# Rework of the start of the expert layers and of the retention layer: which engine makes the first weight split, and the order of router split, second-half normalisation and mask clearing

A Trainium2 kernel in raw Bass, reviewed for correctness before it was run.

## The reference

~~~python
import numpy as np
import jax
import jax.numpy as jnp
def _softmax(x, axis=-1):
    return jax.nn.softmax(x, axis=axis)
def _gelu(x):
    return jax.nn.gelu(x, approximate=True)
def _silu(x):
    return jax.nn.silu(x)
def _sigmoid(x):
    return jax.nn.sigmoid(x)
def _layernorm(x, axis=-1, eps=1e-05):
    m = jnp.mean(x, axis=axis, keepdims=True)
    v = jnp.var(x, axis=axis, keepdims=True)
    return (x - m) / jnp.sqrt(v + eps)
def _scatter_add(tgt, idx, src, axis=0):
    return tgt.at[idx].add(src)
def _segment_sum(src, seg, n):
    return jax.ops.segment_sum(src, seg, n)
kernel_name = 'mk_seq_preln_d2_jaxref_r8_9b7748'
def setup_inputs(seed: int=0):
    np.random.seed(seed)
    _w = jnp.asarray
    def _L0_attn_setup():
        import jax, jax.numpy as jnp
        import numpy as np
        B, S, D = (2, 512, 256)
        H, DK, DV = (16, 128, 128)
        SEG = 64
        UPDATE = 'delta'
        CAUSAL = True
        key = jax.random.key(seed)
        ks = jax.random.split(key, 6)
        s = 0.02
        return {'x': jax.random.normal(ks[0], (B, S, D), jnp.float32), 'Wq': jax.random.normal(ks[1], (D, H * DK), jnp.float32) * s, 'Wk': jax.random.normal(ks[2], (D, H * DK), jnp.float32) * s, 'Wv': jax.random.normal(ks[3], (D, H * DV), jnp.float32) * s, 'Wo': jax.random.normal(ks[4], (H * DV, D), jnp.float32) * s, 'betas': jax.random.normal(ks[5], (1, H, 1, DV), jnp.float32)}
    _L0_attn_in = _L0_attn_setup()
    def _L0_ffn_setup():
        import jax, jax.numpy as jnp
        import numpy as np
        H = 256
        I = 176
        E = 16
        K = 2
        SI = I * 2
        def _swiglu(gu, inter):
            g, u = (gu[..., :inter], gu[..., inter:])
            return jax.nn.silu(g) * u
        key = jax.random.key(seed)
        ks = jax.random.split(key, 6)
        s = 0.02
        hidden_states = jax.random.normal(ks[0], (1, 128, H), dtype=jnp.float32)
        gate_w = jax.random.normal(ks[1], (E, H), dtype=jnp.float32) * s
        w_gate_up = jax.random.normal(ks[2], (E, H, 2 * I), dtype=jnp.float32) * s
        w_down = jax.random.normal(ks[3], (E, I, H), dtype=jnp.float32) * s
        shared_gate_up = jax.random.normal(ks[4], (H, 2 * SI), dtype=jnp.float32) * s
        shared_down = jax.random.normal(ks[5], (SI, H), dtype=jnp.float32) * s
        return {'hidden_states': hidden_states, 'gate_w': gate_w, 'w_gate_up': w_gate_up, 'w_down': w_down, 'shared_gate_up': shared_gate_up, 'shared_down': shared_down}
    _L0_ffn_in = _L0_ffn_setup()
    def _L1_attn_setup():
        import jax, jax.numpy as jnp
        import numpy as np
        HIDDEN = 256
        GAMMA = 0.96875
        SCALE_BASE = 64
        def _xpos(x, downscale=False):
            B, L, d = x.shape
            half = d // 2
            scale_vec = (jnp.arange(0, d, 2, dtype=jnp.float32) + 0.4 * d) / (1.4 * d)
            power = jnp.arange(L, dtype=jnp.float32) / SCALE_BASE
            scale = scale_vec[None, :] ** power[:, None]
            inv_freq = 1.0 / 10000.0 ** (jnp.arange(half, dtype=jnp.float32) / half)
            sinusoid = jnp.arange(L, dtype=jnp.float32)[:, None] * inv_freq[None, :]
            sin, cos = (jnp.sin(sinusoid), jnp.cos(sinusoid))
            if downscale:
                scale = 1.0 / scale
            sin_s = jnp.repeat(sin * scale, 2, axis=-1)
            cos_s = jnp.repeat(cos * scale, 2, axis=-1)
            x1 = x[..., 0::2]
            x2 = x[..., 1::2]
            rot = jnp.stack((-x2, x1), axis=-1).reshape(x.shape)
            return x * cos_s[None] + rot * sin_s[None]
        def _decay_matrix(L):
            n = jnp.arange(L)[:, None]
            m = jnp.arange(L)[None, :]
            mask = n >= m
            D = jnp.where(mask, GAMMA ** jnp.maximum(n - m, 0).astype(jnp.float32), 0.0)
            return D
        key = jax.random.key(seed)
        kx, kq, kk, kv = jax.random.split(key, 4)
        B, S, H = (4, 256, HIDDEN)
        X = jax.random.normal(kx, (B, S, H), dtype=jnp.float32)
        W_Q = jax.random.normal(kq, (H, H), dtype=jnp.float32) / H
        W_K = jax.random.normal(kk, (H, H), dtype=jnp.float32) / H
        W_V = jax.random.normal(kv, (H, H), dtype=jnp.float32) / H
        return {'X': X, 'W_Q': W_Q, 'W_K': W_K, 'W_V': W_V}
    _L1_attn_in = _L1_attn_setup()
    def _L1_ffn_setup():
        import jax, jax.numpy as jnp
        import numpy as np
        B, S, H, I, E = (2, 256, 256, 176, 8)
        TOP_K = 2
        key = jax.random.key(seed)
        k0, k1, k2, k3, k4 = jax.random.split(key, 5)
        scale = float(np.sqrt(2.0 / (H + I)))
        return {'hidden_states': jax.random.normal(k0, (B, S, H), dtype=jnp.float32), 'router_w': jax.random.normal(k1, (E, H), dtype=jnp.float32) * H ** (-0.5), 'gate_w': jax.random.normal(k2, (E, I, H), dtype=jnp.float32) * scale, 'up_w': jax.random.normal(k3, (E, I, H), dtype=jnp.float32) * scale, 'down_w': jax.random.normal(k4, (E, H, I), dtype=jnp.float32) * scale}
    _L1_ffn_in = _L1_ffn_setup()
    _d = {'L0_attn_x': _L0_attn_in['x'], 'L0_attn_Wq': _L0_attn_in['Wq'], 'L0_attn_Wk': _L0_attn_in['Wk'], 'L0_attn_Wv': _L0_attn_in['Wv'], 'L0_attn_Wo': _L0_attn_in['Wo'], 'L0_attn_betas': _L0_attn_in['betas'], 'L0_ffn_gate_w': _L0_ffn_in['gate_w'], 'L0_ffn_w_gate_up': _L0_ffn_in['w_gate_up'], 'L0_ffn_w_down': _L0_ffn_in['w_down'], 'L0_ffn_shared_gate_up': _L0_ffn_in['shared_gate_up'], 'L0_ffn_shared_down': _L0_ffn_in['shared_down'], 'L1_attn_W_Q': _L1_attn_in['W_Q'], 'L1_attn_W_K': _L1_attn_in['W_K'], 'L1_attn_W_V': _L1_attn_in['W_V'], 'L1_ffn_router_w': _L1_ffn_in['router_w'], 'L1_ffn_gate_w': _L1_ffn_in['gate_w'], 'L1_ffn_up_w': _L1_ffn_in['up_w'], 'L1_ffn_down_w': _L1_ffn_in['down_w']}
    _x0 = _d['L0_attn_x']
    _d['L0_attn_x'] = jax.random.normal(jax.random.fold_in(jax.random.key(seed), 1), (1, 1024, 256), dtype=_x0.dtype)
    del _x0
    return _d
def reference(L0_attn_x, L0_attn_Wq, L0_attn_Wk, L0_attn_Wv, L0_attn_Wo, L0_attn_betas, L0_ffn_gate_w, L0_ffn_w_gate_up, L0_ffn_w_down, L0_ffn_shared_gate_up, L0_ffn_shared_down, L1_attn_W_Q, L1_attn_W_K, L1_attn_W_V, L1_ffn_router_w, L1_ffn_gate_w, L1_ffn_up_w, L1_ffn_down_w):
    def _L0_attn_ref(x, Wq, Wk, Wv, Wo, betas):
        import jax, jax.numpy as jnp
        import numpy as np
        B, S, D = (2, 512, 256)
        H, DK, DV = (16, 128, 128)
        SEG = 64
        UPDATE = 'delta'
        CAUSAL = True
        Bsz, seq, _ = x.shape
        nseg = seq // SEG
        q = (x @ Wq).reshape(Bsz, seq, H, DK).transpose(0, 2, 1, 3)
        k = (x @ Wk).reshape(Bsz, seq, H, DK).transpose(0, 2, 1, 3)
        v = (x @ Wv).reshape(Bsz, seq, H, DV).transpose(0, 2, 1, 3)
        qs = q.reshape(Bsz, H, nseg, SEG, DK).transpose(2, 0, 1, 3, 4)
        ks_ = k.reshape(Bsz, H, nseg, SEG, DK).transpose(2, 0, 1, 3, 4)
        vs = v.reshape(Bsz, H, nseg, SEG, DV).transpose(2, 0, 1, 3, 4)
        causal_mask = jnp.tril(jnp.ones((SEG, SEG), bool))
        scale = DK ** 0.5
        beta = jax.nn.sigmoid(betas)
        def step(carry, seg):
            mem, z = carry
            qq, kk, vv = seg
            sigma_q = jax.nn.elu(qq) + 1.0
            scores = jnp.einsum('bhsk,bhtk->bhst', qq, kk) / scale
            if CAUSAL:
                scores = jnp.where(causal_mask, scores, -jnp.inf)
            att_dot = jax.nn.softmax(scores, axis=-1) @ vv
            att_mem = sigma_q @ mem / (sigma_q @ z)
            sigma_k = jax.nn.elu(kk) + 1.0
            if UPDATE == 'linear':
                mem_new = mem + jnp.einsum('bhsk,bhsv->bhkv', sigma_k, vv)
            else:
                delta = vv - sigma_k @ mem / (sigma_k @ z)
                mem_new = mem + jnp.einsum('bhsk,bhsv->bhkv', sigma_k, delta)
            z_new = z + sigma_k.sum(axis=-2, keepdims=True).transpose(0, 1, 3, 2)
            att = beta * att_mem + (1.0 - beta) * att_dot
            out = att.reshape(Bsz, SEG, H * DV) @ Wo
            return ((mem_new, z_new), out)
        mem0 = jnp.zeros((Bsz, H, DK, DV), x.dtype)
        z0 = jnp.ones((Bsz, H, DK, 1), x.dtype) / DK
        _, outs = jax.lax.scan(step, (mem0, z0), (qs, ks_, vs))
        return outs.transpose(1, 0, 2, 3).reshape(Bsz, seq, D)
    def _L0_ffn_ref(hidden_states, gate_w, w_gate_up, w_down, shared_gate_up, shared_down):
        import jax, jax.numpy as jnp
        import numpy as np
        H = 256
        I = 176
        E = 16
        K = 2
        SI = I * 2
        def _swiglu(gu, inter):
            g, u = (gu[..., :inter], gu[..., inter:])
            return jax.nn.silu(g) * u
        orig_shape = hidden_states.shape
        x = hidden_states.reshape(-1, H)
        logits = jnp.einsum('th,eh->te', x, gate_w)
        scores = jax.nn.softmax(logits, axis=-1)
        topk_w, topk_idx = jax.lax.top_k(scores, K)
        combine = jnp.sum(jax.nn.one_hot(topk_idx, E, dtype=x.dtype) * topk_w[..., None], axis=1)
        gu = jnp.einsum('th,ehj->etj', x, w_gate_up)
        h = _swiglu(gu, I)
        y = jnp.einsum('eti,eih,te->th', h, w_down, combine)
        gu_s = x @ shared_gate_up
        y = y + _swiglu(gu_s, SI) @ shared_down
        return y.reshape(orig_shape)
    def _L1_attn_ref(X, W_Q, W_K, W_V):
        import jax, jax.numpy as jnp
        import numpy as np
        HIDDEN = 256
        GAMMA = 0.96875
        SCALE_BASE = 64
        def _xpos(x, downscale=False):
            B, L, d = x.shape
            half = d // 2
            scale_vec = (jnp.arange(0, d, 2, dtype=jnp.float32) + 0.4 * d) / (1.4 * d)
            power = jnp.arange(L, dtype=jnp.float32) / SCALE_BASE
            scale = scale_vec[None, :] ** power[:, None]
            inv_freq = 1.0 / 10000.0 ** (jnp.arange(half, dtype=jnp.float32) / half)
            sinusoid = jnp.arange(L, dtype=jnp.float32)[:, None] * inv_freq[None, :]
            sin, cos = (jnp.sin(sinusoid), jnp.cos(sinusoid))
            if downscale:
                scale = 1.0 / scale
            sin_s = jnp.repeat(sin * scale, 2, axis=-1)
            cos_s = jnp.repeat(cos * scale, 2, axis=-1)
            x1 = x[..., 0::2]
            x2 = x[..., 1::2]
            rot = jnp.stack((-x2, x1), axis=-1).reshape(x.shape)
            return x * cos_s[None] + rot * sin_s[None]
        def _decay_matrix(L):
            n = jnp.arange(L)[:, None]
            m = jnp.arange(L)[None, :]
            mask = n >= m
            D = jnp.where(mask, GAMMA ** jnp.maximum(n - m, 0).astype(jnp.float32), 0.0)
            return D
        B, S, H = X.shape
        Q = _xpos(X @ W_Q)
        K = _xpos(X @ W_K, downscale=True)
        V = X @ W_V
        D = _decay_matrix(S)
        att = jnp.einsum('bnh,bmh->bnm', Q, K) * D[None]
        return att @ V
    def _L1_ffn_ref(hidden_states, router_w, gate_w, up_w, down_w):
        import jax, jax.numpy as jnp
        import numpy as np
        B, S, H, I, E = (2, 256, 256, 176, 8)
        TOP_K = 2
        b, s, h = hidden_states.shape
        e = router_w.shape[0]
        x = hidden_states.reshape(-1, h)
        logits = jnp.einsum('th,eh->te', x, router_w)
        top_vals, top_idx = jax.lax.top_k(logits, TOP_K)
        top_w = jax.nn.softmax(top_vals, axis=-1)
        expert = top_idx[:, 0]
        weight = top_w[:, 0]
        gate = jnp.einsum('th,eih->eti', x, gate_w)
        up = jnp.einsum('th,eih->eti', x, up_w)
        act = jax.nn.silu(gate) * up
        out_e = jnp.einsum('eti,ehi->eth', act, down_w)
        combine = jax.nn.one_hot(expert, e, dtype=x.dtype) * weight[:, None]
        out = jnp.einsum('eth,te->th', out_e, combine)
        return out.reshape(b, s, h)
    x = L0_attn_x
    x = x + _L0_attn_ref(_layernorm(x, axis=-1), L0_attn_Wq, L0_attn_Wk, L0_attn_Wv, L0_attn_Wo, L0_attn_betas)
    x = x + _L0_ffn_ref(_layernorm(x, axis=-1), L0_ffn_gate_w, L0_ffn_w_gate_up, L0_ffn_w_down, L0_ffn_shared_gate_up, L0_ffn_shared_down)
    x = x + _L1_attn_ref(_layernorm(x, axis=-1), L1_attn_W_Q, L1_attn_W_K, L1_attn_W_V)
    x = x + _L1_ffn_ref(_layernorm(x, axis=-1), L1_ffn_router_w, L1_ffn_gate_w, L1_ffn_up_w, L1_ffn_down_w)
    return x
_drawn_inputs = setup_inputs
def setup_inputs(seed=0):
    import zlib
    import numpy as np
    out = dict(_drawn_inputs(seed))
    spreads = {}
    factors = {'L0_attn_Wq': 3.739,
     'L0_attn_Wk': 3.565,
     'L0_ffn_gate_w': 3.831,
     'L0_ffn_w_gate_up': 4.658,
     'L0_ffn_w_down': 3.663}
    for name, (base, spread) in spreads.items():
        noise = np.random.default_rng([zlib.crc32(name.encode()), seed]).standard_normal(out[name].shape)
        drawn = base * np.exp(spread * noise) if base else spread * noise
        out[name] = jnp.asarray(drawn.astype(out[name].dtype))
    for name, factor in factors.items():
        out[name] = (out[name] * factor).astype(out[name].dtype)
    return out
~~~

## The kernel before

This version passed the check below.

Parts that the change does not touch are left out, as marked.

~~~python
from contextlib import ExitStack
import concourse.bass as bass
from concourse import mybir
F32 = mybir.dt.float32
F32R = mybir.dt.float32r
BF16 = mybir.dt.bfloat16
ALU = mybir.AluOpType
ACT = mybir.ActivationFunctionType
AX = mybir.AxisListType
P = 128
T = 1024
D = 256
NT = T // P
KD = D // P
HALF = T // 2
TPH = NT // 2
EPS = 1e-5
H, DK, SEG = 16, 128, 64
NSEG = T // SEG
HQ = 4
NQ = H // HQ
GROUP = 2
MC = DK + 1
SCORE_SCALE = float(1.0 / DK ** 0.5)
GAMMA, SCALE_BASE = 0.96875, 64
INTER = 176
E0, E1 = 16, 8
SHARED = 2 * INTER
LARGE = 1e30
def fr(ap):
    return ap.bitcast(F32)
class Norm:
    def __init__(self, nc, ctx, x, ident):
        def sb(name, shape, dt=F32):
            return ctx.enter_context(nc.sbuf_tensor(name, shape, dt))
        def sem(name):
            return ctx.enter_context(nc.semaphore(name))
# ... lines 38 to 47 left out
    def set_power(self, pool):
        pool.memset(self.power[:, :], -0.5).then_inc(self.power_set, 1)
        pool.wait_ge(self.power_set, 1)
    def invert(self, pool, n, half):
        tiles = slice(half * TPH, (half + 1) * TPH)
        pool.wait_ge(self.var_eps_done, 2 * n + half + 1)
        pool.tensor_tensor(self.rstd[:, tiles], self.var_eps[:, tiles], self.power[:, tiles], ALU.pow)\
            .then_inc(self.rstd_done, 1)
    def statistics(self, dve, n, half):
        tiles = range(half * TPH, (half + 1) * TPH)
# ... lines 58 to 66 left out
    def normalise(self, dve, n, half):
        dve.wait_ge(self.rstd_done, 2 * n + half + 1)
        for j in range(half * TPH, (half + 1) * TPH):
            dve.tensor_scalar(self.xn[n][:, j, :], self.x[:, j, :], self.mean_var[:, j, 0:1],
                              self.rstd[:, j:j + 1], ALU.subtract, ALU.mult).then_inc(self.xn_done, 1)
    def turn(self, pe, n, half, banks):
        for k in range(KD):
# ... lines 74 to 94 left out
class Carried:
    def __init__(self, nc, ctx):
        def sem(name):
            return ctx.enter_context(nc.semaphore(name))
        self.space = ctx.enter_context(nc.sbuf_tensor("carried", [P, HQ, T], F32))
# ... lines 100 to 103 left out
        self.y_out = ctx.enter_context(nc.sbuf_tensor("out_rows", [P, D], F32))
# ... lines 105 to 109 left out
class ExpertTiles:
    def __init__(self, experts, weights, shared):
        n_tiles = experts * INTER // P
        self.weights, self.shared = weights, shared
# ... lines 114 to 118 left out
        self.par_of = [(q - nb) % 2 for q in range(nb)]
    def load(self, sp, stage, tile, loaded):
        kind, j, rows = tile
        w = self.weights
# ... lines 123 to 129 left out
        for i, src in ((0, gate), (1, up)):
            dst = stage[:, i, :].rearrange("p (k n) -> p k n", k=KD)[:, :, 0:rows]
            sp.dma_start(dst, src.rearrange("(k p) n -> p k n", p=P)).then_inc(loaded, 16)
        sp.dma_start(stage[0:rows, 2, :], down).then_inc(loaded, 16)
    def load_first(self, sp, carried):
        for q in range(2):
            self.load(sp, carried.tiles[self.par_of[q]], self.before[q], carried.tile_loaded[q])
def split3(pe, out, stationary, moving, first, last, **kw):
    (sh, sl), (mh, ml) = stationary, moving
    pe.matmul(out, sh, mh, start=first, stop=False, **kw)
    pe.matmul(out, sh, ml, start=False, stop=False, **kw)
    return pe.matmul(out, sl, mh, start=False, stop=last, **kw)
def delta_attention(nc, outer, norm, carried, x, ident, ident_ready, scratch, x_in, Wq, Wk, Wv, Wo, betas, mask_in,
                    next_tiles):
    with ExitStack() as ctx:
        def sb(name, shape, dt=F32):
            return ctx.enter_context(nc.sbuf_tensor(name, shape, dt))
        def sem(name):
            return outer.enter_context(nc.semaphore(name))
        def bank(name):
            return ctx.enter_context(nc.psum_tensor(name, [P, HALF], F32))
        A = [bank(f"ahead{i}") for i in range(2)]
        L = [bank(f"local{i}") for i in range(2)]
        KQ = [bank(f"readings{g}") for g in range(2)]
        MM = [bank(f"memory{g}") for g in range(2)]
# ... lines 155 to 206 left out
        STAGES, STEPS = 2 * NQ, NSEG // 2
        PROJECT_AT = {0: [0], 1: [1], 2: [2], 3: [3], 4: [4], 5: [5], 6: [6], 7: [7], 8: [8], 9: [9, 10], 10: [11]}
        SIGMA_K_AT = {11: [0, 1], 12: [2], 14: [3]}
        SIGMA_K_BANK = (0, 1, 0, 0)
        OUT_AT = {12: range(0, 3), 13: range(3, 8), 14: range(8, 10), 15: range(10, 16)}
        READINGS_AT = {1: 0, 3: 1, 4: 2, 5: 3}
        READINGS_BANK = (1, 1, 0, 1)
# ... lines 214 to 220 left out
        with nc.Block() as block:
            @block.sync
            def _(sp):
                x_tiles = x_in.rearrange("a (t p) n -> p (a t) n", p=P)
                for t in range(2):
                    sp.dma_start(x[:, t * TPH:(t + 1) * TPH, :], x_tiles[:, t * TPH:(t + 1) * TPH, :])\
                      .then_inc(x_loaded[t], 16)
                sp.dma_start(w_staged[:, :, :], w_cols(Wq, 0)).then_inc(w_loaded, 16)
                sp.dma_start(mask[:, :], mask_in).then_inc(mask_loaded, 16)
                sp.dma_start(beta_t[:, :], betas).then_inc(beta_loaded, 16)
                def load_weights(w, turn, splits):
                    sp.wait_ge(low_done, splits)
                    sp.dma_start(w_staged[:, :, :], w_cols(w, turn)).then_inc(w_loaded, 16)
                def store_out(it, half, n):
                    tokens = scratch.rearrange("(b s q h m) d -> b s q h m d", b=2, s=STEPS, h=HQ, m=4)
# ... lines 236 to 243 left out
                load_weights(Wk, 0, 4)
                def turn(it, first, last):
                    load_weights(Wv, it, 6 * it + 5)
                    if not first:
# ... lines 248 to 258 left out
                sp.wait_ge(sigma_ready, 8 * STAGES)
                sp.dma_start(x[:, 0:TPH, :], x_tiles[:, 0:TPH, :]).then_inc(carried.x_reloaded[0], 16)
                sp.wait_ge(sc_ready, 2 * STAGES)
                next_tiles.load_first(sp, carried)
                sp.wait_ge(bt_ready, 4 * STAGES)
                sp.dma_start(x[:, TPH:NT, :], x_tiles[:, TPH:NT, :]).then_inc(carried.x_reloaded[1], 16)
                store_out(NQ - 1, 0, STAGES - 2)
                sp.wait_ge(y_stored, 64 * (STAGES - 1))
                sp.dma_start(y_in, scratch.rearrange("(t p) d -> p t d", p=P)[:, 0:TPH, :])\
                  .then_inc(carried.y_loaded[0], 16)
                store_out(NQ - 1, 1, STAGES - 1)
            @block.gpsimd
            def _(pool):
                pool.memset(ones[:, :], 1.0).then_inc(consts_set, 1)
                pool.memset(ones_row[:, :], 1.0).then_inc(consts_set, 1)
                pool.memset(seed_row[:, :], 0.0).then_inc(consts_set, 1)
# ... lines 275 to 280 left out
                one = ones[:, 0:1].unsqueeze(2).to_broadcast([P, KD, HQ * DK])
                def split(i, n, start=None, first=False):
                    if start is not None:
                        pool.wait_ge(start_loaded[start], 16)
                        w_stage = at_start[start]
                    else:
                        pool.wait_ge(w_loaded, 16 if first else 16 * n - 32)
                        w_stage = w_staged
                    pool.tensor_tensor(w_high[i][:, :, :], w_stage[:, :, :], one, ALU.mult).then_inc(high_done, 1)
                    pool.wait_ge(high_done, n)
                    pool.tensor_tensor(w_low[i][:, :, :], w_stage[:, :, :], fr(w_high[i][:, :, :]),
                                       ALU.subtract).then_inc(low_done, 1)
# ... lines 293 to 306 left out
                def probabilities(n, before=True):
# ... lines 308 to 310 left out
                    for par in range(2):
                        rows = slice(par * SEG, (par + 1) * SEG)
                        pool.tensor_tensor(probs[rows, :, par * SEG:(par + 1) * SEG], sm[rows, :, :],
                                           rs[rows, :].unsqueeze(2).to_broadcast([SEG, NT, SEG]), ALU.mult)\
                            .then_inc(p_ready, 1)
                def stage(n, first=False, value_weights=True, key_weights=True):
                    if value_weights:
                        pool.wait_ge(low_done, 3 * n + 5)
# ... lines 319 to 350 left out
            def _(pe):
# ... lines 352 to 429 left out
                def project_out(half, part):
                    rows = att[:, half, :, :].rearrange("p h t -> p (h t)")
                    for i in part:
                        last = pe.matmul(A[1][:, 0:D], rows[:, i::H], wo[:, i, :], start=(i == 0), stop=(i == H - 1))
                        if i == H - 1:
                            last.then_inc(wo_ready, 1)
                def slot(it, half, m, first, last):
                    n = 2 * it + half
                    ahead, behind = not (last and half), not (first and not half)
# ... lines 439 to 483 left out
                    if behind and m in OUT_AT:
# ... lines 485 to 490 left out
                        project_out(1 - half, OUT_AT[m])
                def turn(it, first, last):
                    for half in range(2):
                        n = 2 * it + half
# ... lines 495 to 533 left out
            def _(act):
# ... lines 535 to 538 left out
                def copy_projection(n, half, u):
                    act.wait_ge(proj_ready, 12 * n + u + 1)
                    if u < 8:
# ... lines 542 to 544 left out
                        act.activation((qT, kT)[u // 4][:, u % 4, half * HALF:(half + 1) * HALF], A[u % 2][:, :],
                                       ACT.Copy).then_inc(qk_copied, 1)
                    else:
                        act.activation(v[:, half * TPH + u - 8, :], A[u % 2][:, :], ACT.Copy).then_inc(v_copied, 1)
                def copy_sigma_k(n, half, h):
                    act.wait_ge(skt_ready, 4 * n + h + 1)
# ... lines 551 to 553 left out
                def copy_memory(it, g, n):
                    act.wait_ge(upd_ready[g], 16 * it + n + 1)
                    act.activation(mz[g][:, :, :], MM[g][:, 0:GROUP * MC].rearrange("p (h c) -> p h c", h=GROUP),
                                   ACT.Copy).then_inc(mem_copied[g], 1)
                def scale_reading(it, g, s):
                    half, pair, par = s // STEPS, s % STEPS // 2, s % 2
# ... lines 560 to 568 left out
                def copy_probs(n, pp):
                    for hh in range(2):
                        act.wait_ge(pT_ready, 4 * n + 2 * pp + hh + 1)
                        act.activation(pTs[hh][:, :], L[hh][:, :], ACT.Copy).then_inc(pTs_ready, 1)
                def scale_local(n, half, pp):
                    for hh in range(2):
                        h = GROUP * pp + hh
                        act.wait_ge(bt_ready, 4 * n + h + 1)
                        act.activation(att[:, half, h, :], L[hh][:, :], ACT.Copy, scale=one_less_q[:, h:h + 1])\
                           .then_inc(bt_copied, 1)
                def copy_out(n, first=False):
                    if not first:
                        act.wait_ge(y_stored, 64 * n)
                    act.wait_ge(wo_ready, n + 1)
                    act.activation(y_out[:, :], A[1][:, 0:D], ACT.Copy).then_inc(y_copied, 1)
                def slot(it, half, m, first, last):
                    n = 2 * it + half
                    if not (last and half):
# ... lines 587 to 596 left out
                    if m in (11, 15):
                        if m == 11 and not half:
                            act.wait_ge(beta_q_set, it + 1)
                        scale_local(n, half, (m - 11) // 4)
                def turn(it, first, last):
                    for half in range(2):
                        for at in range(STEPS):
# ... lines 604 to 622 left out
            def _(dve):
# ... lines 624 to 634 left out
                dve.wait_ge(beta_step, 2)
                dve.tensor_scalar(one_less_beta[:, :], beta[:, :], -1.0, 1.0, ALU.mult, ALU.add).then_inc(beta_step, 1)
                def sigma(n, half, u):
                    i, h = u // 4, u % 4
# ... lines 639 to 689 left out
                def set_beta(it):
                    dve.tensor_scalar(beta_q[:, :], beta[:, bass.ts(it, HQ)], 1.0, None, ALU.mult)
                    dve.tensor_scalar(one_less_q[:, :], one_less_beta[:, bass.ts(it, HQ)], 1.0, None, ALU.mult)\
                       .then_inc(beta_q_set, 1)
                def slot(it, half, m, first, last):
                    n = 2 * it + half
                    ahead, behind = not (last and half), not (first and not half)
# ... lines 697 to 706 left out
                    if m == 7 and not half:
                        set_beta(it)
                def turn(it, first, last):
                    for half in range(2):
                        dve.wait_ge(v_copied, 8 * it + 4 * half + 4)
# ... lines 712 to 726 left out
                norm.normalise(dve, 1, 0)
def add_out(dve, carried, x, half):
    tiles = slice(half * TPH, (half + 1) * TPH)
    dve.wait_ge(carried.x_reloaded[half], 16)
    dve.wait_ge(carried.y_loaded[half], 16)
    dve.tensor_tensor(x[:, tiles, :], x[:, tiles, :], carried.y_in, ALU.add).then_inc(carried.x_added, 1)
    dve.wait_ge(carried.x_added, half + 1)
def experts_layer(nc, outer, norm, carried, x, ident, ident_ready, tag, experts, w, tiles, scratch=None, next_w=None,
                  out=None):
    with ExitStack() as ctx:
        def sb(name, shape, dt=F32):
            return ctx.enter_context(nc.sbuf_tensor(f"{name}_{tag}", shape, dt))
        def sem(name):
            return outer.enter_context(nc.semaphore(f"{name}_{tag}"))
        def bank(name):
            return ctx.enter_context(nc.psum_tensor(f"{name}_{tag}", [P, HALF], F32))
        E = experts
# ... lines 744 to 752 left out
        G, U, C, R = bank("gate"), bank("up"), bank("weights"), bank("routing")
# ... lines 754 to 787 left out
        N = 1 if shared else 3
        with nc.Block() as block:
            @block.sync
            def _(sp):
                if shared:
                    sp.wait_ge(carried.y_stored, 64 * 2 * NQ)
                    sp.dma_start(carried.y_in, scratch.rearrange("(t p) d -> p t d", p=P)[:, TPH:NT, :])\
                      .then_inc(carried.y_loaded[1], 16)
                sp.dma_start(router[:, :, :], w["router"].rearrange("(k p) e -> p k e", p=P))\
                  .then_inc(router_loaded, 16)
                sp.dma_start(rank[:, :], w["rank"]).then_inc(rank_loaded, 16)
                sp.dma_start(spread32[:, :], w["spread"]).then_inc(spread_loaded, 16)
                if shared:
                    for i in range(3):
                        sp.dma_start(carried.retention_w[i], next_w[i].rearrange("(k p) n -> p k n", p=P))\
                          .then_inc(carried.retention_w_loaded[i], 16)
                for q in range(2, nb):
                    sp.wait_ge(split_done, q - 1)
                    tiles.load(sp, stage[par_of[q]], before[q], loaded[par_of[q]])
                with sp.Fori(0, turns) as i:
                    for a in range(2):
                        sp.wait_ge(split_done, 2 * i + nb + a - 1)
                        tiles.load(sp, stage[a], ("expert", 2 * i + peeled + a, P), loaded[a])
                if out is not None:
                    for half in range(2):
                        at = slice(half * TPH, (half + 1) * TPH)
                        sp.wait_ge(added, 2 * half + 2)
                        sp.dma_start(out.rearrange("a (t p) n -> p (a t) n", p=P)[:, at, :], x[:, at, :])\
                          .then_inc(stored, 16)
                    sp.wait_ge(stored, 32)
            @block.gpsimd
            def _(pool):
                pool.memset(ones[:, :], 1.0).then_inc(pool_step, 1)
                pool.memset(parts[:, :, :], 0.0).then_inc(pool_step, 1)
                pool.wait_ge(pool_step, 2)
                def split(par, n):
                    pool.tensor_tensor(w_high[par][:, :, :], stage[par][:, :, :],
                                       ones[:, 0:1].unsqueeze(2).to_broadcast([P, 3, D]), ALU.mult)\
                        .then_inc(high_done, 1)
                    pool.wait_ge(high_done, n)
                    pool.tensor_tensor(w_low[par][:, :, :], stage[par][:, :, :], fr(w_high[par][:, :, :]),
                                       ALU.subtract).then_inc(split_done, 1)
                def norm_and_router():
                    norm.invert(pool, N, 1)
                    pool.wait_ge(norm.rstd_done, 2 * N + 2)
                    pool.wait_ge(router_loaded, 16)
                    pool.tensor_tensor(router_high[:, :, :], router[:, :, :],
                                       ones[:, 0:1].unsqueeze(2).to_broadcast([P, KD, E]), ALU.mult)\
                        .then_inc(pool_step, 1)
                    pool.wait_ge(pool_step, 3)
                    pool.tensor_tensor(router_low[:, :, :], router[:, :, :], fr(router_high[:, :, :]),
                                       ALU.subtract).then_inc(router_split, 1)
                    pool.wait_ge(router_split, 1)
                for q in range(2):
                    pool.wait_ge(carried.tile_loaded[q], 48 if shared else 96)
                    split(par_of[q], q + 1)
                    if q == (1 if shared else 0):
                        pool.wait_ge(split_done, q + 1)
                        norm_and_router()
                seen = [0, 0]
                for q in range(2, nb):
                    par = par_of[q]
                    seen[par] += 1
                    pool.wait_ge(loaded[par], 48 * seen[par])
                    pool.wait_ge(down_done, max(n for n in range(2 * nb) if order[n][0] == q - 2) + 1)
                    split(par, q + 1)
                with pool.Fori(0, turns) as i:
                    for a in range(2):
                        pool.wait_ge(loaded[a], 48 * i + 48 * par_count[a] + 48)
                        pool.wait_ge(down_done, 4 * i + 2 * (nb + a) - 2)
                        split(a, 2 * i + nb + a + 1)
                if out is None:
                    norm.invert(pool, N + 1, 0)
            def rows_of(q):
                return before[q][2] if q < nb else P
            @block.tensor
            def _(pe):
                pe.wait_ge(ident_ready, 2)
                norm.turn(pe, N, 0, acc)
                norm.wait_split(pe, N, 0)
                def logits(half):
                    if half == 0:
                        pe.wait_ge(router_split, 1)
# ... lines 871 to 875 left out
                def turn_logits():
# ... lines 877 to 879 left out
                    last.then_inc(l_ready, 1)
                def gate_up(n, half, par, rows, first=False):
                    cols = slice(half * HALF, (half + 1) * HALF)
                    for i, b in ((0, G), (1, U)):
# ... lines 884 to 893 left out
                def weights(n, j, half, again=True):
                    if again:
                        pe.wait_ge(h_done, n - 1 - shared_units)
                    pe.matmul((C, R)[half][:, :], spread[:, bass.ts(j, P)], combT[:, half * HALF:(half + 1) * HALF],
                              start=True, stop=True).then_inc(c_ready, 1)
                def down(n, half, buf, par, rows, first=False):
                    pe.wait_ge(hl_done, n + 1)
                    d = (w_high[par][0:rows, 2, :], w_low[par][0:rows, 2, :])
# ... lines 902 to 907 left out
                def turn_combine():
                    pe.wait_ge(comb_ready, 1)
                    for half in range(2):
                        for t in range(TPH):
                            j = half * TPH + t
                            last = pe.transpose((R, C)[half][:, t * P:(t + 1) * P], parts[:, j, :], ident[:, :])
                        last.then_inc(cT_ready, 1)
                    pe.wait_ge(combT_ready, 2)
                    pe.wait_ge(spread_ready, 1)
                def peeled_weights(n):
                    q, half = order[n]
                    if before[q][0] == "expert":
                        weights(n, before[q][1], half, n - 2 >= shared_units)
                def peeled_down(n):
                    q, half = order[n]
                    down(n, half, n % 2, par_of[q], before[q][2], q == 0)
                for n in range(2 * nb):
                    q, half = order[n]
                    pe.wait_ge(split_done, q + 1)
                    gate_up(n, half, par_of[q], before[q][2], n == 0)
                    if n == (1 if shared else 0):
                        logits(0)
                        if shared:
                            peeled_down(0)
                        norm.turn(pe, N, 1, acc)
                        norm.wait_split(pe, N, 1)
                        logits(1)
                        continue
                    if n == (2 if shared else 1):
                        turn_logits()
                    if n == with_routing:
                        turn_combine()
                        if not shared:
                            peeled_weights(0)
                            for m in range(1, n + 1):
                                peeled_weights(m)
                                peeled_down(m - 1)
                            continue
                    if n > with_routing:
                        peeled_weights(n)
                    if n and (shared or n > with_routing):
                        peeled_down(n - 1)
                with pe.Fori(0, turns) as i:
                    for a in range(2):
                        for half in range(2):
                            n = 4 * i + 2 * (nb + a) + half
                            if half == 0:
                                pe.wait_ge(split_done, 2 * i + nb + a + 1)
                            gate_up(n, half, a, P)
                            weights(n, 2 * i + peeled + a, half)
                            down(n - 1, 1 - half, 1 - half, a if half else 1 - a, P)
                down(2 * total - 1, 1, 1, 1, P)
            @block.scalar
            def _(act):
                norm.high(act, N, 0, acc)
                def logits():
                    for half in range(2):
                        act.wait_ge(lT_ready, half + 1)
                        act.activation(logitsT[:, half * HALF:(half + 1) * HALF], (R, C)[half][0:E, :], ACT.Copy)\
                           .then_inc(lT_copied, 1)
                def route_exp():
                    act.wait_ge(to_exp, 1)
                    if shared:
                        act.activation(s[:, :, :], s[:, :, :], ACT.Exp).then_inc(exp_done, 1)
                    else:
                        act.activation(best_share[:, :], second_less_best[:, :], ACT.Exp).then_inc(exp_done, 1)
                def silu(n, half, rows):
                    act.wait_ge(g_ready, n + 1)
                    act.activation(sg[half][0:rows, :], G[0:rows, :], ACT.Silu).then_inc(silu_done, 1)
                def high(n, half, rows, again=True, weighted=True):
                    if weighted:
                        act.wait_ge(h_done, n + 1 - shared_units)
                    else:
                        act.wait_ge(h1_done, n + 1)
                    if again:
                        act.wait_ge(down_done, n - 1)
                    act.activation(h_high[half][0:rows, :], ht[half][0:rows, :], ACT.Copy).then_inc(hh_done, 1)
                for n in range(2 * nb):
                    silu(n, n % 2, rows_of(n // 2))
# ... lines 987 to 991 left out
                    if n == with_routing - 1:
                        act.wait_ge(spread_loaded, 16)
                        act.activation(spread[:, :], spread32[:, :], ACT.Copy).then_inc(spread_ready, 1)
                    if n == with_routing:
                        for half in range(2):
# ... lines 997 to 1009 left out
            def _(dve):
                steps = [0]
                def step(ins):
                    steps[0] += 1
                    ins.then_inc(route, 1)
                    dve.wait_ge(route, steps[0])
                def wide(a):
                    return a[:, :].unsqueeze(2).to_broadcast([P, NT, E])
                def first_max(src, mx, key, out):
                    step(dve.tensor_reduce(mx[:, :], src[:, :, :], AX.X, ALU.max))
                    step(dve.tensor_tensor(eq[:, :, :], src[:, :, :], wide(mx), ALU.is_equal))
                    step(dve.tensor_tensor(eq[:, :, :], eq[:, :, :],
                                           rank[:, :].unsqueeze(1).to_broadcast([P, NT, E]), ALU.mult))
                    step(dve.tensor_reduce(key[:, :], eq[:, :, :], AX.X, ALU.max))
                    step(dve.tensor_tensor(out[:, :, :], eq[:, :, :], wide(key), ALU.is_equal))
                def parts_of_combine():
                    step(dve.tensor_copy(c_part[0][:, :, :], comb[:, :, :]))
                    step(dve.tensor_tensor(c_rest[:, :, :], comb[:, :, :], c_part[0][:, :, :], ALU.subtract))
                    step(dve.tensor_copy(c_part[1][:, :, :], c_rest[:, :, :]))
                    dve.wait_ge(pool_step, 2)
                    dve.tensor_copy(parts[:, :, 0:E], c_part[0][:, :, :])
                    dve.tensor_copy(parts[:, :, 32:32 + E], c_part[1][:, :, :])
                    dve.tensor_tensor(parts[:, :, 64:64 + E], c_rest[:, :, :], c_part[1][:, :, :], ALU.subtract)\
                       .then_inc(comb_ready, 1)
                def without_best():
                    step(dve.scalar_tensor_tensor(out=s2[:, :, :], in0=best[0][:, :, :], scalar=-LARGE, in1=s[:, :, :],
                                                  op0=ALU.mult, op1=ALU.add))
                def softmax_to_exp():
                    step(dve.tensor_reduce(m[0][:, :], s[:, :, :], AX.X, ALU.max))
                    dve.tensor_tensor(s[:, :, :], s[:, :, :], wide(m[0]), ALU.subtract).then_inc(to_exp, 1)
                def softmax():
                    dve.wait_ge(exp_done, 1)
                    step(dve.tensor_reduce(m[1][:, :], s[:, :, :], AX.X, ALU.add))
                    step(dve.reciprocal(m[2][:, :], m[1][:, :]))
                    step(dve.tensor_tensor(s[:, :, :], s[:, :, :], wide(m[2]), ALU.mult))
                def gate(n, half, rows):
                    dve.wait_ge(u_ready, n + 1)
                    dve.wait_ge(silu_done, n + 1)
                    dve.tensor_tensor(ht[half][0:rows, :], sg[half][0:rows, :], U[0:rows, :], ALU.mult)\
                       .then_inc(h1_done, 1)
                def weigh(n, half):
                    dve.wait_ge(h1_done, n + 1)
                    dve.wait_ge(c_ready, n + 1 - shared_units)
                    dve.tensor_tensor(ht[half][:, :], ht[half][:, :], (C, R)[half][:, :], ALU.mult).then_inc(h_done, 1)
                def low(n, half, rows):
                    dve.wait_ge(hh_done, n + 1)
# ... lines 1056 to 1125 left out
def retention(nc, outer, norm, carried, x, ident, ident_ready, tables, decay_in, next_tiles):
    with ExitStack() as ctx:
        def sb(name, shape, dt=F32):
            return ctx.enter_context(nc.sbuf_tensor(f"{name}_r", shape, dt))
        def sem(name):
            return outer.enter_context(nc.semaphore(f"{name}_r"))
        B = [ctx.enter_context(nc.psum_tensor(f"bank{i}_r", [P, HALF], F32)) for i in range(8)]
# ... lines 1133 to 1150 left out
        s_ready, att_done, out_ready, added = sem("scores_ready"), sem("att_done"), sem("out_ready"), sem("added")
        units = [(0, 0), (1, 0), (0, 1), (1, 1)]
        unit_banks = [(B[4], B[5]), (B[6], B[7]), (B[0], B[1]), (B[2], B[3])]
        chunks = [(i, c, min(HALF, T - c)) for i in range(NT) for c in range(i * P, T, HALF)]
        chunks_to = [sum(1 for c in chunks if c[0] <= i) for i in range(NT)]
        with nc.Block() as block:
            @block.sync
            def _(sp):
                for i, t in enumerate(tables):
                    sp.dma_start(cos_sin[:, i, :], t).then_inc(tables_loaded, 16)
                sp.dma_start(decay[:, :], decay_in).then_inc(decay_loaded, 16)
                next_tiles.load_first(sp, carried)
            @block.gpsimd
            def _(pool):
                pool.memset(ones[:, :], 1.0).then_inc(ones_set, 1)
                pool.wait_ge(ones_set, 1)
                for i in range(3):
                    pool.wait_ge(w_loaded[i], 16)
                    pool.tensor_tensor(w_high[i][:, :, :], w_stage[i][:, :, :],
                                       ones[:, 0:1].unsqueeze(2).to_broadcast([P, KD, D]), ALU.mult)\
                        .then_inc(high_done, 1)
                    pool.wait_ge(high_done, i + 1)
                    pool.tensor_tensor(w_low[i][:, :, :], w_stage[i][:, :, :], fr(w_high[i][:, :, :]),
                                       ALU.subtract).then_inc(w_split, 1)
                    if i == 0:
                        pool.wait_ge(w_split, 1)
                        norm.invert(pool, 2, 1)
                        pool.wait_ge(norm.rstd_done, 6)
                for u in range(4):
                    if u >= 2:
                        pool.wait_ge(qk_split, u - 1)
                    for part, op in ((0, ALU.subtract), (1, ALU.add)):
                        pool.wait_ge(prod_done, 2 * u + part + 1)
                        pool.tensor_tensor(turned[u % 2][:, part, :], prod[u % 2][:, 2 * part, :],
                                           prod[u % 2][:, 2 * part + 1, :], op).then_inc(turn_done, 1)
                norm.invert(pool, 3, 0)
            @block.tensor
            def _(pe):
                pe.wait_ge(ident_ready, 2)
# ... lines 1190 to 1226 left out
                                          (qk_high[1][:, k, i * P:(i + 1) * P], qk_low[1][:, k, i * P:(i + 1) * P]),
                                          (qk_high[0][:, k, c:c + w], qk_low[0][:, k, c:c + w]), k == 0, k == KD - 1)
                        last.then_inc(s_ready, 1)
                def output(i):
                    pe.wait_ge(v_copied, 4)
                    pe.wait_ge(att_done, chunks_to[i])
                    for j in range(i, NT):
                        last = pe.matmul(B[4 + j // 2][:, j % 2 * D:(j % 2 + 1) * D], att[i][:, (j - i) * P:(j - i + 1) * P],
                                         v[:, i, :], start=(i == 0 and j % 2 == 0), stop=True, skip_group_check=True)
                        if j == i and i % 2:
                            last.then_inc(out_ready, 1)
                scores(0)
                for i in range(NT):
                    if i < NT - 1:
                        scores(i + 1)
                    output(i)
            @block.scalar
            def _(act):
                for half in range(2):
                    norm.high(act, 2, half, B[0:4])
                def high(u):
                    qk, half = units[u]
                    act.wait_ge(turn_done, 2 * u + 2)
                    act.activation(qk_high[qk][:, :, half * HALF:(half + 1) * HALF], turned[u % 2][:, :, :], ACT.Copy)\
                       .then_inc(qk_high_done, 1)
                def copy_v(b):
                    act.wait_ge(v_ready, 2 * b + 2)
                    act.activation(v[:, 2 * b:2 * b + 2, :], B[4 + b][:, :].rearrange("p (t d) -> p t d", t=2), ACT.Copy)\
                       .then_inc(v_copied, 1)
                high(0)
                high(1)
                copy_v(0)
                copy_v(1)
                high(2)
                copy_v(2)
                copy_v(3)
                high(3)
            @block.vector
            def _(dve):
# ... lines 1266 to 1271 left out
                def products(u):
# ... lines 1273 to 1279 left out
                    for part, (a, b) in enumerate(((even, odd), (odd, even))):
                        dve.tensor_tensor(prod[u % 2][:, 2 * part, :], a[:, :], cos, ALU.mult)
                        dve.tensor_tensor(prod[u % 2][:, 2 * part + 1, :], b[:, :], sin, ALU.mult).then_inc(prod_done, 1)
                def low(u):
                    qk, half = units[u]
# ... lines 1285 to 1309 left out
def build(nc, ins, out):
    with ExitStack() as outer:
        x = outer.enter_context(nc.sbuf_tensor("x", [P, NT, D], F32))
        ident = outer.enter_context(nc.sbuf_tensor("ident", [P, P], F32))
        ident_ready = outer.enter_context(nc.semaphore("ident_ready"))
# ... lines 1315 to 1322 left out
        scratch = nc.dram_tensor("attention_out", (T, D), F32).ap()
# ... lines 1324 to 1339 left out
def shape_constants(np):
# ... lines 1341 to 1350 left out
    for n, e in ((0, E0), (1, E1)):
        tables[f"rank{n}"] = np.tile(e - np.arange(e), (P, 1))
# ... lines 1353 to 1374 left out
def kernel(**inputs):
# ... lines 1376 to 1381 left out
    ins = {n: nc.dram_tensor(n, a.shape, F32, kind="ExternalInput").ap() for n, a in arrays.items()}
    out = nc.dram_tensor("out", (1, T, D), F32, kind="ExternalOutput").ap()
# ... lines 1384 to 1387 left out
~~~

## The change

The change shortens the start-up of three phases. ScalarE, idle at that point, rounds the first weight tile (first retention matrix) to its high part, so GpSimd only has to subtract to get the low part. The clearing of `parts` moves off the front of the GpSimd queue, and the router split goes ahead of the second-half normalisation in the shared layer. In the other layer TensorE turns the second half before computing the first half's logits.

~~~diff
--- before.py
+++ after.py
@@ -817,34 +817,41 @@
                     sp.wait_ge(stored, 32)
             @block.gpsimd
             def _(pool):
                 pool.memset(ones[:, :], 1.0).then_inc(pool_step, 1)
-                pool.memset(parts[:, :, :], 0.0).then_inc(pool_step, 1)
-                pool.wait_ge(pool_step, 2)
-                def split(par, n):
-                    pool.tensor_tensor(w_high[par][:, :, :], stage[par][:, :, :],
-                                       ones[:, 0:1].unsqueeze(2).to_broadcast([P, 3, D]), ALU.mult)\
-                        .then_inc(high_done, 1)
+                pool.wait_ge(pool_step, 1)
+                def split(par, n, first=False):
+                    if not first:
+                        pool.tensor_tensor(w_high[par][:, :, :], stage[par][:, :, :],
+                                           ones[:, 0:1].unsqueeze(2).to_broadcast([P, 3, D]), ALU.mult)\
+                            .then_inc(high_done, 1)
                     pool.wait_ge(high_done, n)
                     pool.tensor_tensor(w_low[par][:, :, :], stage[par][:, :, :], fr(w_high[par][:, :, :]),
                                        ALU.subtract).then_inc(split_done, 1)
-                def norm_and_router():
-                    norm.invert(pool, N, 1)
-                    pool.wait_ge(norm.rstd_done, 2 * N + 2)
+                def split_router():
                     pool.wait_ge(router_loaded, 16)
                     pool.tensor_tensor(router_high[:, :, :], router[:, :, :],
                                        ones[:, 0:1].unsqueeze(2).to_broadcast([P, KD, E]), ALU.mult)\
                         .then_inc(pool_step, 1)
-                    pool.wait_ge(pool_step, 3)
+                    pool.wait_ge(pool_step, 2)
                     pool.tensor_tensor(router_low[:, :, :], router[:, :, :], fr(router_high[:, :, :]),
                                        ALU.subtract).then_inc(router_split, 1)
                     pool.wait_ge(router_split, 1)
+                    pool.memset(parts[:, :, :], 0.0).then_inc(pool_step, 1)
+                    pool.wait_ge(pool_step, 3)
+                def invert_second_half():
+                    norm.invert(pool, N, 1)
+                    pool.wait_ge(norm.rstd_done, 2 * N + 2)
                 for q in range(2):
                     pool.wait_ge(carried.tile_loaded[q], 48 if shared else 96)
-                    split(par_of[q], q + 1)
-                    if q == (1 if shared else 0):
-                        pool.wait_ge(split_done, q + 1)
-                        norm_and_router()
+                    split(par_of[q], q + 1, q == 0)
+                    pool.wait_ge(split_done, q + 1)
+                    if q == 0 and not shared:
+                        invert_second_half()
+                        split_router()
+                    if q == 1 and shared:
+                        split_router()
+                        invert_second_half()
                 seen = [0, 0]
                 for q in range(2, nb):
                     par = par_of[q]
                     seen[par] += 1
@@ -925,12 +932,14 @@
                     q, half = order[n]
                     pe.wait_ge(split_done, q + 1)
                     gate_up(n, half, par_of[q], before[q][2], n == 0)
                     if n == (1 if shared else 0):
-                        logits(0)
                         if shared:
+                            logits(0)
                             peeled_down(0)
                         norm.turn(pe, N, 1, acc)
+                        if not shared:
+                            logits(0)
                         norm.wait_split(pe, N, 1)
                         logits(1)
                         continue
                     if n == (2 if shared else 1):
@@ -958,8 +967,10 @@
                             down(n - 1, 1 - half, 1 - half, a if half else 1 - a, P)
                 down(2 * total - 1, 1, 1, 1, P)
             @block.scalar
             def _(act):
+                act.wait_ge(carried.tile_loaded[0], 48 if shared else 96)
+                act.activation(w_high[par_of[0]][:, :, :], stage[par_of[0]][:, :, :], ACT.Copy).then_inc(high_done, 1)
                 norm.high(act, N, 0, acc)
                 def logits():
                     for half in range(2):
                         act.wait_ge(lT_ready, half + 1)
@@ -1025,9 +1036,9 @@
                 def parts_of_combine():
                     step(dve.tensor_copy(c_part[0][:, :, :], comb[:, :, :]))
                     step(dve.tensor_tensor(c_rest[:, :, :], comb[:, :, :], c_part[0][:, :, :], ALU.subtract))
                     step(dve.tensor_copy(c_part[1][:, :, :], c_rest[:, :, :]))
-                    dve.wait_ge(pool_step, 2)
+                    dve.wait_ge(pool_step, 3)
                     dve.tensor_copy(parts[:, :, 0:E], c_part[0][:, :, :])
                     dve.tensor_copy(parts[:, :, 32:32 + E], c_part[1][:, :, :])
                     dve.tensor_tensor(parts[:, :, 64:64 + E], c_rest[:, :, :], c_part[1][:, :, :], ALU.subtract)\
                        .then_inc(comb_ready, 1)
@@ -1165,11 +1176,12 @@
                 pool.memset(ones[:, :], 1.0).then_inc(ones_set, 1)
                 pool.wait_ge(ones_set, 1)
                 for i in range(3):
                     pool.wait_ge(w_loaded[i], 16)
-                    pool.tensor_tensor(w_high[i][:, :, :], w_stage[i][:, :, :],
-                                       ones[:, 0:1].unsqueeze(2).to_broadcast([P, KD, D]), ALU.mult)\
-                        .then_inc(high_done, 1)
+                    if i:
+                        pool.tensor_tensor(w_high[i][:, :, :], w_stage[i][:, :, :],
+                                           ones[:, 0:1].unsqueeze(2).to_broadcast([P, KD, D]), ALU.mult)\
+                            .then_inc(high_done, 1)
                     pool.wait_ge(high_done, i + 1)
                     pool.tensor_tensor(w_low[i][:, :, :], w_stage[i][:, :, :], fr(w_high[i][:, :, :]),
                                        ALU.subtract).then_inc(w_split, 1)
                     if i == 0:
@@ -1241,8 +1253,10 @@
                         scores(i + 1)
                     output(i)
             @block.scalar
             def _(act):
+                act.wait_ge(w_loaded[0], 16)
+                act.activation(w_high[0][:, :, :], w_stage[0][:, :, :], ACT.Copy).then_inc(high_done, 1)
                 for half in range(2):
                     norm.high(act, 2, half, B[0:4])
                 def high(u):
                     qk, half = units[u]
~~~

## The check

The check is the build for the chip, then a run in the instruction-level simulator with its race detector on. The run must end, and the outputs must be finite and agree with the reference within bounds. The ways it can end:

A. it passes
B. a data race: two accesses to the same memory (SBUF, PSUM or DRAM) that nothing orders, a PSUM bank conflict among them
C. a semaphore race: a wait that different increments can meet, or an increment or clear that is not ordered with a wait and can change what the wait sees
D. deadlock or hang: instructions wait on each other for ever, whether the build finds the cycle, the simulator stops, or the run times out
E. NaN or inf turns up in an output or on the way
F. wrong values: finite, but they differ from the reference by more than the check allows
G. a read of memory that was never written or still holds another tile's data, or an access out of bounds
H. the build refuses the kernel: no space, an operand or instruction that the hardware rules do not allow, or a check of the builder such as low-precision accumulation
I. the chip stops the program with an error

## The review, before the run

**`high_done`, now raised by two engines (least trust).**
- In `experts_layer`, ScalarE raises it once, on the `w_high[par_of[0]]` copy. GpSimd's `split(par_of[0], 1, True)` skips its own multiply and waits for 1.
- GpSimd's first increment comes at q = 1, after that wait, and takes the count to 2 for `wait_ge(high_done, 2)`. Later splits still find n at split n, including `2 * i + nb + a + 1` in the loop.
- No GpSimd increment can stand in for ScalarE's, because each is issued after the wait for 1.
- Retention follows the same pattern: ScalarE gives 1, and `if i:` leaves GpSimd to give 2 and 3 against waits for `i + 1`.

**`w_high[par_of[0]]`.**
- ScalarE writes it. GpSimd reads it after `high_done`. TensorE reads it after `split_done`, which GpSimd raises afterwards.
- The next GpSimd write to this parity waits on `down_done`, as before.

**`stage[par_of[0]]`.**
- ScalarE reads it behind the same `tile_loaded[0]` count GpSimd uses: 48 in the first layer, 96 in the second, from three DMAs of 16 per load.
- The reload for q = 2 waits for `split_done` 1. That subtract follows `high_done` 1, so ScalarE's read is finished.

**Reuse of SBUF between phases.**
- ScalarE now writes at the very start of a block, without the delays GpSimd had, so this needs a barrier at the end of each block.
- The old code already relied on one. Retention's sync program calls `next_tiles.load_first` over the tile buffers with no wait on the previous layer's last splits, and it loads `cos_sin` unguarded. That version passed.
- The carried tiles and retention weights live in `carried`, outside the per-layer allocations.

**`pool_step` and `parts`.**
- The increments are now ones = 1, `router_high` = 2, `parts` memset = 3. GpSimd waits for 1, 2 and 3 in that order.
- DVE's write to `parts` waits for 3, and TensorE's transposes wait for `comb_ready`.
- The old code cleared `parts` first and needed the zeros to survive, so nothing can have used that memory in between. The later memset is safe.

**Deadlock, shared layer.**
- `split_router` now precedes `invert_second_half`. It needs only `router_loaded`, whose DMA follows `y_stored` and needs nothing from GpSimd in this block.
- `logits(0)` gets `router_split` earlier than before.

**Deadlock, other layer.**
- GpSimd inverts the second half, then splits the router, as before.
- TensorE's `norm.turn(pe, N, 1, acc)` depends on normalised rows, which come through `rstd_done` and not through the logits.
- ScalarE's `logits()` copies both halves, so it must already come after the second-half `norm.high`. For ScalarE, turning first only removes a constraint.
- ScalarE's new opening wait is met by a DMA issued in an earlier block.

**PSUM.**
- `logits(0)` goes to R and the turn goes to `acc`. The logits keep their order, so `lT_ready` still counts 1 then 2.
- `norm.high` for half 1 can now overlap `logits(0)`. It writes the second 512 columns while TensorE reads the first 512, as `gate_up`'s `cols` shows. The body of `norm.turn` is not shown, but its bank argument is unchanged.

**Numerics and legality.**
- `ACT.Copy` already makes `h_high`, `qk_high` and `spread`, so a ScalarE copy into a rounded operand is an established form here.
- The low part is the stage minus the rounded value actually stored, so it stays consistent with whatever rounding ScalarE applies.
- Shapes match: `[P, 3, D]` to `[P, 3, D]`, and `[P, KD, D]` in retention.
- GpSimd read the same whole stage before, so no new uninitialised bytes are touched.
- The Trainium skill's GPSIMD Engine Reference says consecutive Pool instructions are no barrier between its cores. The dependent pairs here still have explicit waits.

Chances: A 91%, B 3%, C 2%, D 1%, E 0.5%, F 1%, G 0.5%, H 0.7%, I 0.3%.

Forecast: A

## The result

The version passed the check.

## Which parts matter

Each of these was run through the same check:

- the change without its part at lines 1169 to 1245 (from `pool.tensor_tensor(w_high[i][:, :, :], w_stage[i][:, :, :],`) of the kernel before: passed the check

## Why

The run ended with values in bounds and no race reported. The new ScalarE writes and the moved GpSimd work each have a wait that covers them.

**The first high part.** ScalarE waits on `carried.tile_loaded[0]` for 48 or 96, the same count GpSimd uses. It then copies into `w_high[par_of[0]]` and raises `high_done` to 1.
- GpSimd skips its multiply through `if not first:`, waits for 1, then subtracts. Its multiply for q = 1 takes the count to 2, and each later split n finds n. In the loop the wait is for `2 * i + nb + a + 1`, one more than the splits before it.
- No GpSimd increment can stand in for ScalarE's, because each is issued after the wait for 1.
- Had GpSimd kept its own multiply for the first tile, two engines would write one buffer. The count would also run one ahead, so a later wait for n could pass before multiply n had finished (not run).

**The stage buffer.** ScalarE is a new reader of `stage[par_of[0]]`. The next load of that parity is q = 2, which waits for `split_done` to reach 1. The subtract that raises it comes after `high_done`, and ScalarE's increment sits on the copy itself. The DMA therefore starts after both reads.

**`parts` and `pool_step`.** The increments now come in the order ones, `router_high`, `parts` memset, and GpSimd waits for 1, 2 and 3 in that order.
- DVE's wait moved from 2 to 3 together with the memset. Left at 2, in the other layer no printed wait would put DVE's write to `parts` after the end of the memset (not run). In the shared layer the second-half `rstd_done`, which GpSimd raises after its wait for 3 and DVE's normalisation waits for, would still order the two.
- Left at 3, the router's wait would stand in GpSimd's program ahead of the memset that supplies the third increment. GpSimd would then wait on itself (not run).

**Order of work.** In the shared layer `split_router` needs `router_loaded`, and no wait in front of that DMA depends on GpSimd's work in this block. In the other layer TensorE turns the second half before `logits(0)`. GpSimd still inverts the second half before it splits the router, so the second-half `rstd_done` does not wait for the router; that DVE's part does not wait for the logits either rests on the pass, as its order is left out above. `logits(0)` still precedes `logits(1)`.

**Retention.** ScalarE waits on `w_loaded[0]`, copies and raises `high_done` to 1. `if i:` leaves GpSimd to raise it to 2 and 3, against waits for `i + 1`.

**Numbers.** The low part is the stage minus the `w_high` actually stored, so the pair stays consistent whichever engine rounded it.

**What the runs settle.** The change without its retention part also passed. The expert-layer part therefore holds without it, and the retention part is not needed for correctness. No run separates the edits inside the expert layers. The bodies of `norm.turn` and `norm.high` are left out above, so the use of `acc` rests on the unchanged call and on the pass. Safe reuse of SBUF at the start of a block rests on the earlier code's unguarded loads and on the pass.

## On a chip

The pass does not show whether a ScalarE Copy into `w_high` rounds on the chip as it does in the simulator; nothing shown settles that, though the subtraction in the code uses the stored value. It also does not show whether the moved work saves time, because no timing is given.

## The review in hindsight

The forecast was right. The deciding step was the count on `high_done`: "No GpSimd increment can stand in for ScalarE's, because each is issued after the wait for 1." That closes the obvious danger of one semaphore raised by two engines.

The follow-on through `split_done` to the reload of `stage` was worked out with the right numbers. So was the shift of DVE's wait on `pool_step` to 3.

Some steps were inferences rather than readings, among them these two. The safety of an early ScalarE write at the start of a block was argued from unguarded loads in the version that already passed. The overlap of `norm.high` with `logits(0)` was argued from `gate_up`'s `cols`. Both are reasonable from the printed lines, and the pass agrees with them. The review said openly that the body of `norm.turn` was not shown.

## What to carry to other kernels

When a producing instruction moves to another engine, recount its semaphore from zero: if the waits keep their numbers, the old producer must drop exactly the increment the new one adds, and none of its later increments may be able to stand in for that one at a wait, as here, where each is issued after a wait on it. Follow the new reader as well, and check that the next overwrite of its source waits on something that comes after its read has finished. When an initialising write moves behind other increments of the same semaphore, the waits of its consumers must move with it, unless something else still orders them after the write.
